# A change to a kernel

A Trainium2 kernel in raw Bass. Each change is traced through the code before it is run; then its result is given, and at the end why.

## The inputs

From the reference program:

~~~python
kernel_name = 'mk_flamingo_gated_d1_seqx_r4_92af99'
~~~

The reference program's inputs, by name, type and shape:

~~~text
x: float32 [4, 512, 512]
ctx_2048: float32 [4, 512, 512]
g_xattn: float32 [1]
g_ffn: float32 [1]
L0_xattn_Wq: float32 [512, 512]
L0_xattn_bq: float32 [512]
L0_xattn_Wk: float32 [512, 512]
L0_xattn_bk: float32 [512]
L0_xattn_Wv: float32 [512, 512]
L0_xattn_bv: float32 [512]
L0_xattn_Wo: float32 [512, 512]
L0_xattn_bo: float32 [512]
L0_ffn_weight: float32 [512, 512]
L0_ffn_scale_weight: float32 [512]
L0_ffn_bias: float32 [512]
~~~

## The kernel

This version passes the check below. Parts that the changes do not touch are left out, as marked.

~~~python
from contextlib import ExitStack
import concourse.bass as bass
from concourse import mybir
F32 = mybir.dt.float32
F32R = mybir.dt.float32r
ALU = mybir.AluOpType
ACT = mybir.ActivationFunctionType
AXIS_X = mybir.AxisListType.X
P = 128
B, S, D = 4, 512, 512
H, HD = 16, 32
KC = D // P
QH = P // HD
TILES = 2
TOK = TILES * P
CHUNKS = B * S // TOK
PER_B = S // TOK
OCT = 8
OCTS = P // OCT
# ... lines 20 to 22 left out
GROUPS = QH
GT = TOK // GROUPS
ROWS = P // 2
ROW_TOK = OCT // 2
EIGHTS = GT // OCT
PAD = ROWS // HD
ACT_TOKENS = {0: 1, CHUNKS - 1: 2}
POOL_OCTS = 6
EPS = 1e-5
HI, LO = 0, 1
DMA = 16
# ... lines 34 to 39 stand in the diff
def gated_attention_kernel(nc, x, ctx_t, g_attn, g_ffn, wq_t, bq, wk_t, bk, wv_t, bv, wo_t, bo,
                           wf_t, scale, bf, v_scratch, out):
    stack = ExitStack()
    with stack:
        def sb(name, shape, dt=F32):
            return stack.enter_context(nc.sbuf_tensor(name, shape, dt))
        def psum(name, banks=1):
            return stack.enter_context(nc.psum_tensor(name, [P, banks * BANK], F32))
        def sem(name):
            return stack.enter_context(nc.semaphore(name))
        weights = {n: sb(f"{n}_parts", [P, 2, KC, D], F32R) for n in ("wv", "wq", "wk", "wo", "wf")}
# ... lines 51 to 53 left out
        bq_col, bk_col = sb("bq_col", [P, KC]), sb("bk_col", [P, KC])
        bv_row, bo_row, bf_row = sb("bv_row", [P, D]), sb("bo_row", [P, D]), sb("bf_row", [P, D])
        scale_row = sb("scale_row", [P, D])
# ... lines 57 to 59 left out
        x_norm = sb("x_norm", [P, TILES, D])
        x_res = sb("x_res", [P, TILES, D])
        stats = [sb(f"stats{i}", [P, TILES, 6]) for i in (1, 2)]
        moments = [sb(f"moments{i}", [P, TILES, 2]) for i in (1, 2)]
        var_eps = [sb(f"var_eps{i}", [P, TILES]) for i in (1, 2)]
        rstd = [sb(f"rstd{i}", [P, TILES]) for i in (1, 2)]
        ctx_raw = sb("ctx_raw", [P, KC, TOK])
        ctx_parts = sb("ctx_parts", [P, 2, KC, TOK], F32R)
        xa_parts = sb("xa_parts", [P, 2, KC, TOK], F32R)
        sb("to_64_bytes", [P, 8])
        x2_parts = sb("x2_parts", [P, 2, KC, TOK], F32R)
        q_t, k_t = sb("q_t", [P, GROUPS, KC, GT]), sb("k_t", [P, GROUPS, KC, GT])
        v_or_norm = sb("v_or_norm", [P, TILES, D])
        v_rows = x2_norm = v_or_norm
        q_pad = sb("q_pad", [P, PAD, QH, KC, GT])
        k_rows = sb("k_rows", [P, QH, KC, GT])
        k_keys = sb("k_keys", [P, GT, H])
        v_keys = sb("v_keys", [P, TILES * OCTS, HD])
# ... lines 78 to 81 left out
        inv_total = sb("inv_total", [P, OCTS, 2])
        probs_t = sb("probs_t", [P, OCTS, HT])
        spread = sb("spread", [P, OCTS, HT, ROW_TOK])
        raw_spare = sb("raw_spare", [P, KC * D])
        late = sb("late", [P, 2, TOK * KC])
        x2_spare = sb("x2_spare", [P, TILES, D])
        wf_raw = sb("wf_raw", [P, KC, D // 2])
        last_x1_parts = sb("last_x1_parts", [P, 2, KC, TOK], F32R)
# ... lines 90 to 95 stand in the diff
        turn_ps = [psum(f"turn_ps{i}") for i in range(2)]
        score_ps = [psum(f"score_ps{i}") for i in range(2)]
        attn_ps = psum("attn_ps", 2)
        last_tile = ((acc[1], slice(0, D // 2)), (attn_ps, slice(D // 2, D)))
        biases_in, bv_in, consts_in = sem("biases_in"), sem("bv_in"), sem("consts_in")
        gates_in, scale_in = sem("gates_in"), sem("scale_in")
        x_in, res_in, ctx_in = sem("x_in"), sem("res_in"), sem("ctx_in")
        q_moved, k_moved, k_laid = sem("q_moved"), sem("k_moved"), sem("k_laid")
# ... lines 104 to 109 stand in the diff
        zeroed, consts_made, gates_done, rows_scaled = (
            sem("zeroed"), sem("consts_made"), sem("gates_done"), sem("rows_scaled"))
        w_scaled, w_hi, w_lo = sem("w_scaled"), sem("w_hi"), sem("w_lo")
        v_mm, q_mm, k_mm, o_mm, f_mm = (sem(n) for n in ("v_mm", "q_mm", "k_mm", "o_mm", "f_mm"))
        score_mm, attn_mm, x1_turned, x2_turned = (
            sem(n) for n in ("score_mm", "attn_mm", "x1_turned", "x2_turned"))
        v_out, q_out, k_out, o_out, f_out, a_out = (
            sem(n) for n in ("v_out", "q_out", "k_out", "o_out", "f_out", "a_out"))
        x1_hi, x1_lo, x2_hi, x2_lo, ctx_hi, ctx_lo, at_hi, at_lo = (
            sem(n) for n in ("x1_hi", "x1_lo", "x2_hi", "x2_lo", "ctx_hi", "ctx_lo", "at_hi", "at_lo"))
        s_turned, s_peak, s_sub, s_exp, s_total, s_inv, s_probs, s_back = (
            sem(n) for n in ("s_turned", "s_peak", "s_sub", "s_exp", "s_total", "s_inv", "s_probs", "s_back"))
        spread_dve, spread_pool, spread_act = sem("spread_dve"), sem("spread_pool"), sem("spread_act")
        a_out_dve = sem("a_out_dve")
        n_stats = [sem(f"n{i}_stats") for i in (1, 2)]
        n_aggr = [sem(f"n{i}_aggr") for i in (1, 2)]
        n_eps = [sem(f"n{i}_eps") for i in (1, 2)]
        n_rstd = [sem(f"n{i}_rstd") for i in (1, 2)]
        n_done = [sem(f"n{i}_done") for i in (1, 2)]
# ... lines 129 to 134 stand in the diff
            return rows[bass.ds(c * TOK, TOK), :].rearrange("(t p) n -> p t n", p=P)
        def v_halves(c):
            return v_scratch[bass.ds(c * TOK, TOK), :].rearrange("(r n) d -> r n d", r=2)
        def by_rows(w):
            return w.rearrange("(k p) n -> p k n", p=P)
        W_ORDER = [("wk", wk_t, 0, (0, P, D // 2)), ("wv", wv_t, 2, (0, D // 2)), ("wq", wq_t, 1, (0, D // 2)),
                   ("wo", wo_t, 0, (0, D // 2)), ("wf", wf_t, 3, (0, D // 2))]
        WK, WV, WQ, WO, WF = range(len(W_ORDER))
        def piece(w, n, j):
            starts = (*W_ORDER[n][3], D)
            return w[:, :, starts[j]:starts[j + 1]]
        def attn_rows(t, q):
            return attn_t[HD * q:HD * (q + 1), :, GT * t:GT * (t + 1)].rearrange(
                "p m (o e) -> p m o e", e=ROW_TOK)
        def attn_block(t, q):
            return attn_ps[HD * t:HD * (t + 1), :].rearrange(
                "p (o q m e) -> p q m o e", q=QH, m=KC, e=ROW_TOK)[:, q]
        def raw_piece(n, j):
            if n == WF:
                return (x2_spare[:].rearrange("p t (k n) -> p (t k) n", k=KC // TILES), wf_raw[:])[j]
# ... lines 155 to 157 left out
        w_in = {(n, j): sem(f"{w[0]}_in{j}") for n, w in enumerate(W_ORDER) for j in range(len(w[3]))}
        block = stack.enter_context(nc.Block())
        def steps(engine, step, ahead=2):
            step(0)
            step(1)
            with engine.Fori(2, CHUNKS - ahead) as i:
                step(i)
            for i in range(CHUNKS - ahead, CHUNKS + 1):
                step(i)
        def exists(c):
            return not isinstance(c, int) or 0 <= c < CHUNKS
        def first(c):
            return isinstance(c, int) and c == 0
        def final(c):
# ... lines 172 to 177 stand in the diff
            return last_x1_parts if final(c) else xa_parts
        def shared_spread(c):
            return first(c) or final(c)
        def x2_of(c):
            return x2_spare if isinstance(c, int) and c == CHUNKS - 2 else x2
        def f_banks(c, t):
            if final(c) and t == TILES - 1:
                return last_tile
            if isinstance(c, int) and c >= CHUNKS - 3:
                return ((score_ps[t], slice(0, D)),)
            return ((acc[t], slice(0, D)),)
        def groups_of(c, tile, engine):
# ... lines 190 to 200 stand in the diff
                reached(sp, o_out, TILES * c)
                sp.sem_inc(sp_passed, 1)
                sp.dma_start(x_res[:], tiles_of(x_rows, c)).then_inc(res_in, DMA)
            def load_ctx(c):
                reached(sp, ctx_lo, c)
                sp.sem_inc(sp_passed, 1)
                sp.dma_start(ctx_raw[:], ctx_t[:, bass.ds(c * TOK, TOK)].rearrange(
                    "(k p) n -> p k n", p=P)).then_inc(ctx_in, DMA)
            def save_q(c):
                sp.wait_ge(q_out, KC * (c + 1))
                reached(sp, q_moved, DMA * GROUPS * c)
                sp.sem_inc(sp_passed, 1)
                sp.dma_start(q_scratch[:], q_t[:].rearrange("p t m n -> p (t m n)")).then_inc(q_saved, DMA)
            def load_q(c):
                sp.wait_ge(q_saved, DMA * (c + 1))
                sp.sem_inc(sp_passed, 1)
                reached(sp, score_mm, 2 * c)
                for t in range(GROUPS):
                    sp.dma_start(q_pad[HD * t:HD * (t + 1), t % PAD].rearrange("p q m n -> p q (m n)"),
                                 q_scratch[:].rearrange("(q d) (t x) -> t d q x", q=QH, t=GROUPS)[t]
                                 ).then_inc(q_moved, DMA)
            def save_k(c):
                sp.wait_ge(k_out, KC * (c + 1))
                reached(sp, k_moved, DMA * GROUPS * c)
                sp.sem_inc(sp_passed, 1)
                sp.dma_start(k_scratch[:], k_t[:].rearrange("p t m n -> p (t m n)")).then_inc(k_saved, DMA)
            def load_k(c):
                sp.wait_ge(k_saved, DMA * (c + 1))
                sp.sem_inc(sp_passed, 1)
                reached(sp, k_laid, c)
                for t in range(GROUPS):
# ... lines 232 to 237 stand in the diff
                for half in range(2):
                    for r in range(2):
                        part = 2 * half + r
                        sp.dma_start(v_halves(c)[r].rearrange("(t h n) d -> h n t d", t=TILES, h=2)[half],
                                     v_rows[HD * part:HD * (part + 1)]).then_inc(v_saved, DMA)
            def load_v(c):
                sp.wait_ge(v_saved, V_SAVED * (c + 1))
                reached(sp, attn_mm, 2 * c)
                sp.sem_inc(sp_passed, 1)
                for r in range(2):
                    sp.dma_start(v_keys[ROWS * r:ROWS * (r + 1)], v_halves(c)[r].rearrange(
                        "(o e) (g d) -> (e g) o d", e=ROW_TOK, d=HD)).then_inc(v_in, DMA)
            def save_y(c, tiles=range(TILES)):
                for t in tiles:
                    for n, (_, cols) in enumerate(f_banks(c, t)):
                        sp.wait_ge(f_out, TILES * c + t + n + 1)
                        sp.sem_inc(sp_passed, 1)
                        sp.dma_start(out_rows[bass.ds(c * TOK + P * t, P), cols], x2_of(c)[:, t, cols]
# ... lines 256 to 300 left out
            def sync_step(i):
                if first(i):
                    return
                if late_f(i - 2):
                    save_y(i - 2, (0,))
                if exists(i) and not late_f(i - 1):
                    load_res(i)
                if late_f(i - 2):
                    save_y(i - 2, (1,))
                if exists(i + 2):
                    load_ctx(i + 2)
                if exists(i + 1):
                    save_k(i + 1)
                    save_q(i + 1)
                    load_k(i + 1)
# ... lines 316 to 323 stand in the diff
                    load_v(i + 1)
                if exists(i + 3):
                    load_x(i + 3)
            steps(sp, sync_step, ahead=3)
            sp.wait_ge(v_saved, V_SAVED * CHUNKS)
            for t in range(TILES):
                sp.wait_ge(y_saved[t], DMA * (CHUNKS - 1 + (len(last_tile) - 1 if t == TILES - 1 else 0)))
            sp.wait_ge(y_spare_saved, DMA * TILES)
        @block.tensor
        def _(pe):
            def bank_free(user, c, b):
                if user in ("v", "o", "f"):
                    pe.wait_ge({"v": v_out, "o": o_out, "f": f_out}[user], TILES * c + b + 1)
                elif user:
                    pe.wait_ge({"q": q_out, "k": k_out}[user], KC * c + 2 * (b + 1))
            def product(dst, left, right, low_ready=None, right_low_ready=None, right_low_last=False):
                mixed = ((LO, HI), (HI, LO)) if right_low_last else ((HI, LO), (LO, HI))
                terms = [(k, a, b) for a, b in ((HI, HI), *mixed) for k in range(KC)]
                for n, (k, a, b) in enumerate(terms):
                    if low_ready and (k, a) == (0, LO):
                        low_ready()
                    if right_low_ready and (k, b) == (0, LO):
# ... lines 346 to 348 left out
            def rows_layer(parts, w, done, high_ready, low_ready=None, banks=lambda t: ((acc[t], slice(0, D)),),
                           tiles=range(TILES), w_low_ready=None):
                for t in tiles:
                    high_ready(t)
                    for n, (bank, cols) in enumerate(banks(t)):
                        product(bank[:, cols], lambda a, k: parts[:, a, k, P * t:P * (t + 1)],
                                lambda b, k: weights[w][:, b, k, cols],
                                (lambda: low_ready(t)) if low_ready and n == 0 else None,
                                w_low_ready if t == 0 else None, bool(w_low_ready)).then_inc(done, 1)
            def cols_layer(w, parts, done, prev, prev_c, w_new=None, low_ready=None, blocks=range(2)):
                for b in blocks:
                    bank_free(prev, prev_c, b)
                    for m in (2 * b, 2 * b + 1):
                        w_low_ready = None
                        if w_new is not None and P * m in W_ORDER[w_new][3]:
                            ready = pieces_to(w_new, W_ORDER[w_new][3].index(P * m))
                            pe.wait_ge(w_hi, ready)
                            def w_low_ready(ready=ready):
                                pe.wait_ge(w_lo, ready)
                        last = product(acc[b][:, TOK * (m % 2):TOK * (m % 2 + 1)],
                                       lambda a, k: weights[w][:, a, k, P * m:P * (m + 1)],
                                       lambda c, k: parts[:, c, k, :],
                                       w_low_ready, low_ready if m == 0 else None)
                    last.then_inc(done, 1)
            def turn(src, done, t):
                for k in range(KC):
                    last = pe.transpose(turn_ps[t][:, P * k:P * (k + 1)], src[:, t, P * k:P * (k + 1)], ident[:])
                last.then_inc(done, 1)
            def turn_x1(c, prev):
                for t in range(TILES):
                    pe.wait_ge(n_done[0], TILES * c + t + 1)
                    prev(t)
                    turn(x_norm, x1_turned, t)
            def turn_x2(c, prev, tiles=range(TILES)):
                for t in tiles:
                    pe.wait_ge(n_done[1], TILES * c + t + 1)
                    prev(t)
                    turn(x2_norm, x2_turned, t)
            def x1_read(c):
                return lambda t: pe.wait_ge(x1_lo, TILES * c + t + 1)
            def x2_read(c):
                return lambda t: pe.wait_ge(x2_lo, TILES * c + t + 1)
            def v_layer(c, prev="q", t_done=None, prev_c=None):
                def high_ready(t):
# ... lines 393 to 395 left out
                    if first(c) and t == 0:
                        pe.wait_ge(w_hi, pieces_to(WV, 1))
                rows_layer(ctx_parts, "wv", v_mm, high_ready,
                           w_low_ready=(lambda: pe.wait_ge(w_lo, pieces_to(WV, 1))) if first(c) else None)
            def q_layer(c, prev="k", prev_c=None, w_new=None, blocks=range(2)):
                if 0 in blocks:
                    pe.wait_ge(x1_lo, TILES * (c + 1))
                cols_layer("wq", x1_parts(c), q_mm, prev, c if prev_c is None else prev_c, w_new, blocks=blocks)
            def k_layer(c, prev, prev_c, blocks=range(2)):
                if first(c) or first(c - 2):
                    pe.wait_ge(ctx_hi, c + 1)
                    cols_layer("wk", ctx_parts, k_mm, prev, prev_c, WK if first(c) else None,
# ... lines 408 to 411 left out
            def o_layer(c, prev, prev_c, tiles=range(TILES)):
# ... lines 413 to 415 left out
                rows_layer(at_parts(c), "wo", o_mm, high_ready, lambda t: pe.wait_ge(at_lo, TILES * c + t + 1),
                           tiles=tiles)
# ... lines 418 to 422 left out
            def late_f_tile(c, t, within=None):
                def high_ready(t):
                    pe.wait_ge(x2_hi, TILES * c + t + 1)
                    if late_f(c):
                        pe.wait_ge(s_turned, TILES * (CHUNKS - 1) + t + 1)
                    elif final(c) and t == TILES - 1:
# ... lines 429 to 437 left out
            def score(c):
                pe.wait_ge(q_moved, DMA * GROUPS * (c + 1))
                pe.wait_ge(k_laid, c + 1)
                reached(pe, s_turned, 2 * c)
                pe.sem_inc(pe_passed, 1)
                for o in range(EIGHTS):
                    for pair in range(PAIRS):
                        n = GT // 2 * (pair // 2) + ROW_TOK * o + 2 * (pair % 2)
                        for r in range(2):
                            half = slice(ROWS * r, ROWS * (r + 1))
                            last = pe.matmul(
                                score_ps[r][HD * pair:HD * (pair + 1), ROWS * o:ROWS * (o + 1)],
# ... lines 450 to 454 left out
            def attend(c):
                pe.wait_ge(v_in, 2 * DMA * (c + 1))
                reached(pe, a_out, MOVES * c)
                for b, spread_done in enumerate((spread_dve, spread_pool)):
                    if shared_spread(c) and b == 0:
                        pe.wait_ge(spread_dve, c + 1)
                        pe.wait_ge(spread_act, 1 if first(c) else 2)
                    elif not shared_spread(c):
                        pe.wait_ge(spread_done, c + 1 if b == 0 else c)
                    pe.sem_inc(pe_passed, 1)
                    for eight in range(EIGHTS // 2 * b, EIGHTS // 2 * (b + 1)):
                        for t in range(GROUPS):
                            for r in range(2):
                                half = slice(ROWS * r, ROWS * (r + 1))
                                last = pe.matmul(
                                    attn_ps[HD * t:HD * (t + 1), BANK * r + ROWS * eight:BANK * r + ROWS * (eight + 1)],
                                    v_keys[half, EIGHTS * t + eight, :],
                                    spread[half, GROUPS // TILES * eight + t // TILES,
                                           H * (t % TILES):H * (t % TILES + 1), :],
                                    start=True, stop=True)
                    last.then_inc(attn_mm, 1)
# ... lines 476 to 481 left out
            v_layer(0, "k", lambda: turn_x1(0, lambda t: None))
            q_layer(0, "v", 0, WQ)
            k_layer(1, "q", 0, (0,))
            turn_x1(1, x1_read(0))
            k_layer(1, "q", 0, (1,))
            q_layer(1, blocks=(0,))
            def tensor_step(i):
                if final(i - 1):
                    return last_tensor_step(i)
                score(i)
                if late_f(i - 1):
                    k_layer(i + 1, "f", i - 2)
                    q_layer(i + 1)
# ... lines 495 to 501 stand in the diff
                    late_f_tile(i - 2, 0)
                    o_layer(i - 1, "v", i, (1,))
                    late_f_tile(i - 2, 1)
                    turn_x2(i - 1, x2_read(i - 2), (0,))
                    attend(i)
                    return
                if first(i):
                    q_layer(1, blocks=(1,))
                    v_layer(1)
                elif first(i - 1):
                    k_layer(2, "v", 1)
                    pe.wait_ge(w_lo, pieces_to(WO, 1))
                    o_layer(0, "k", 2)
                    q_layer(2, "o", 0)
                else:
                    o_layer(i - 1, "f", i - 2)
                    k_layer(i + 1, "o", i - 1)
# ... lines 519 to 532 stand in the diff
                late_f_tile(i - 2, 1, lambda: turn_x2(i - 1, x2_read(i - 2), (0,)))
                late_f_tile(i - 1, 0, lambda: turn_x2(i - 1, x2_read(i - 2), (1,)))
                late_f_tile(i - 1, 1)
            steps(pe, tensor_step)
        @block.scalar
# ... lines 538 to 549 stand in the diff
                        return
                    if exists(c - 2) and not first(c - 2):
# ... lines 552 to 558 stand in the diff
                turned_hi(x2_parts, x2_turned, x2_hi, c, free, tiles)
            def ctx_high(c):
                act.wait_ge(ctx_in, DMA * (c + 1))
                reached(act, v_mm, 2 * c)
                high(ctx_parts[:, HI], ctx_raw[:]).then_inc(ctx_hi, 1)
            def exp(c):
                act.wait_ge(s_sub, c + 1)
                nc.scalar.activation(probs[:], probs[:], ACT.Exp).then_inc(s_exp, 1)
            def spread_some(c):
                act.wait_ge(s_back, c + 1)
                reached(act, attn_mm, 2 * c)
                if first(c):
# ... lines 571 to 576 left out
            def cols_bias(c, dst, bias, ready, taken, each, done, blocks):
                if 0 in blocks:
                    reached(act, taken, each * c)
                for m in [m for b in blocks for m in (2 * b, 2 * b + 1)]:
                    if m % 2 == 0:
                        act.wait_ge(ready, 2 * c + m // 2 + 1)
                    nc.scalar.activation(
                        dst[:, :, m, :],
                        acc[m // 2][:, TOK * (m % 2):TOK * (m % 2 + 1)].rearrange("p (t n) -> p t n", t=GROUPS),
                        ACT.Identity, bias=bias[:, m:m + 1]).then_inc(done, 1)
# ... lines 587 to 590 left out
            def lay_keys(c):
                act.wait_ge(k_moved, DMA * GROUPS * (c + 1))
                reached(act, score_mm, 2 * c)
                nc.scalar.activation(k_keys[:].rearrange("p n (m q) -> p n m q", q=QH),
                                     k_rows[:].rearrange("p q m n -> p n m q"), ACT.Identity).then_inc(k_laid, 1)
            def attn_copy(c, tile):
                if tile == 0:
                    act.wait_ge(attn_mm, 2 * (c + 1))
                    reached(act, at_lo, TILES * c)
                    if first(c):
                        act.wait_ge(w_lo, pieces_to(WV, 1))
                for t in groups_of(c, tile, "act"):
                    for q in range(QH):
                        nc.scalar.activation(attn_rows(t, q), attn_block(t, q), ACT.Identity).then_inc(a_out, 1)
            def attn_high(c, tile):
                if tile == 0 and late_f(c - 1):
                    act.wait_ge(o_mm, TILES * c)
# ... lines 608 to 615 stand in the diff
                     attn_t[:, :, P * tile:P * (tile + 1)]).then_inc(at_hi, 1)
            def w_high(n, j):
                name = W_ORDER[n][0]
                if n == WF:
                    act.wait_ge(w_scaled, j + 1)
                else:
                    act.wait_ge(w_in[n, j], DMA)
                high(piece(weights[name][:, HI], n, j), raw_piece(n, j)).then_inc(w_hi, 1)
# ... lines 624 to 638 left out
            w_high(WO, 1)
            k_bias(1, (0,))
            x1_high(1)
            k_bias(1, (1,))
            lay_keys(0)
            q_bias(1, (0,))
            def scalar_step(i):
                if final(i - 1):
# ... lines 647 to 654 stand in the diff
                    for t in range(TILES):
                        attn_copy(i, t)
                        attn_high(i, t)
                    x2_high(i - 1)
                    return
                exp(i)
                if final(i):
                    spread_some(i)
# ... lines 663 to 669 left out
                if first(i):
                    q_bias(1, (1,))
                    act.wait_ge(q_out, KC * 2)
                    act.wait_ge(q_moved, DMA * GROUPS)
# ... lines 674 to 684 left out
                if first(i - 1):
# ... lines 686 to 691 left out
                if first(i - 1):
# ... lines 693 to 701 left out
                lay_keys(i + 1)
                attn_copy(i, 1)
                attn_high(i, 1)
                if exists(i + 2):
                    ctx_high(i + 2)
            steps(act, scalar_step)
        @block.vector
# ... lines 709 to 720 stand in the diff
                if which == 1:
                    dve.wait_ge(o_out, TILES * c + t + 1)
                nc.vector.bn_stats(stats[which][:, t, :], src[:, t, :]).then_inc(n_stats[which], 1)
            def variance(which, c, tiles):
                done = TILES * c + tiles[-1] + 1
                dve.wait_ge(n_stats[which], done)
                dve.sem_inc(dve_passed, 1)
                for t in tiles:
                    nc.vector.bn_aggr(moments[which][:, t, :], stats[which][:, t, :]).then_inc(n_aggr[which], 1)
                dve.wait_ge(n_aggr[which], done)
                t = slice(tiles[0], tiles[-1] + 1)
                nc.vector.tensor_scalar(var_eps[which][:, t], moments[which][:, t, 1], EPS, None,
                                        ALU.add).then_inc(n_eps[which], len(tiles))
            def norm_stats(which, src, c, tiles=(0, 1)):
# ... lines 735 to 740 stand in the diff
                    nc.vector.tensor_scalar(dst[:, t, :], src[:, t, :], moments[which][:, t, 0:1],
                                            rstd[which][:, t:t + 1], ALU.subtract, ALU.mult
                                            ).then_inc(n_done[which], 1)
            def second_stats(c, t):
                norm_stats(1, x2_of(c), c, (t,))
            def second_apply(c, t):
                if t == 0:
                    dve.wait_ge(v_saved, V_SAVED * (c + 2 if exists(c + 1) else CHUNKS))
                norm_apply(1, x2_of(c), x2_norm, c, (t,))
            def scale_w(j):
                dve.wait_ge(w_in[WF, j], DMA)
                raw = raw_piece(WF, j)
                nc.vector.tensor_tensor(raw, raw, scale_row[:, D // 2 * j:D // 2 * (j + 1)].unsqueeze(1)
                                        .broadcast_to([P, KC, D // 2]), ALU.mult).then_inc(w_scaled, 1)
            def w_low(n, j):
                name = W_ORDER[n][0]
                dve.wait_ge(w_hi, pieces_to(n, j))
                low(piece(weights[name][:, LO], n, j), raw_piece(n, j),
                    piece(weights[name][:, HI], n, j)).then_inc(w_lo, 1)
            def v_bias(c, t):
                dve.wait_ge(v_mm, TILES * c + t + 1)
                if exists(c - 2):
                    dve.wait_ge(x2_turned, TILES * (c - 1))
                else:
                    reached(dve, v_saved, V_SAVED * c)
# ... lines 766 to 775 left out
            def softmax_a(c):
# ... lines 777 to 779 left out
                for s in range(2):
                    dve.wait_ge(s_peak, 2 * c + s + 1)
                    last = nc.vector.tensor_tensor(probs[:, :, s, :], own(s),
                                                   peak[:, :, s].unsqueeze(2).broadcast_to([P, OCTS, H]),
                                                   ALU.subtract)
                last.then_inc(s_sub, 1)
            def softmax_b(c):
# ... lines 787 to 791 left out
                nc.vector.tensor_tensor(probs[:], probs[:], inv_total[:].unsqueeze(3).broadcast_to([P, OCTS, 2, H]),
                                        ALU.mult).then_inc(s_probs, 1)
# ... lines 794 to 796 left out
            def spread_first(c):
                dve.wait_ge(s_back, c + 1)
                reached(dve, attn_mm, 2 * c)
                if shared_spread(c):
                    own = ACT_TOKENS[c]
                    nc.vector.tensor_tensor(
# ... lines 803 to 806 left out
                        ALU.mult).then_inc(spread_dve, 1)
                    return
                n = OCTS - POOL_OCTS
                nc.vector.tensor_tensor(
                    spread[:, :n].rearrange("p o h t -> p (o h) t"),
                    probs_t[:, :n].rearrange("p o h -> p (o h)").unsqueeze(2).broadcast_to([P, n * HT, ROW_TOK]),
                    same_token[:].unsqueeze(1).broadcast_to([P, n * HT, ROW_TOK]), ALU.mult).then_inc(spread_dve, 1)
            def attn_low(c, t):
                dve.wait_ge(at_hi, TILES * c + t + 1)
# ... lines 816 to 824 stand in the diff
            def f_residual(c, t):
                dve.wait_ge(x2_biased, TILES * c + t + 1)
                for n, (bank, cols) in enumerate(f_banks(c, t)):
                    dve.wait_ge(f_mm, TILES * c + t + n + 1)
                    nc.vector.scalar_tensor_tensor(x2_of(c)[:, t, cols], bank[:, cols], tanh_g[:, 1:2],
                                                   x2_of(c)[:, t, cols], ALU.mult, ALU.add).then_inc(f_out, 1)
            def o_residual(c, t):
                if x2_of(c) is x2:
                    reached(dve, y_saved[t], DMA * (c - 1 if final(c) else c))
                dve.wait_ge(o_mm, TILES * c + t + 1)
                dve.wait_ge(res_biased, TILES * c + t + 1)
                nc.vector.scalar_tensor_tensor(x2_of(c)[:, t, :], acc[t][:], tanh_g[:, 0:1], x_res[:, t, :],
                                               ALU.mult, ALU.add).then_inc(o_out, 1)
            def ctx_low(c):
                dve.wait_ge(ctx_hi, c + 1)
                low(ctx_parts[:, LO], ctx_raw[:], ctx_parts[:, HI]).then_inc(ctx_lo, 1)
# ... lines 841 to 843 left out
            norm_stats(0, x_norm, 0)
            w_low(WV, 0)
            w_low(WV, 1)
            norm_apply(0, x_norm, x_norm, 0)
# ... lines 848 to 850 left out
            turned_lo(xa_parts, x1_hi, x1_lo, 0)
            w_low(WQ, 1)
            v_bias(0, 1)
            norm_stats(0, x_norm, 1)
            norm_apply(0, x_norm, x_norm, 1)
            w_low(WO, 0)
            w_low(WO, 1)
            turned_lo(xa_parts, x1_hi, x1_lo, 1)
            def first_step():
                scores_turn(0)
                softmax_a(0)
                norm_stats(0, x_norm, 2)
                softmax_b(0)
                spread_first(0)
                norm_apply(0, x_norm, x_norm, 2)
# ... lines 866 to 868 left out
            def second_step():
# ... lines 870 to 874 left out
                for row, n in ((bo_row, 0), (bf_row, 1)):
                    nc.vector.tensor_scalar(row[:], row[:], tanh_g[:, n:n + 1], None, ALU.mult).then_inc(rows_scaled, 1)
                softmax_b(1)
                turned_lo(xa_parts, x1_hi, x1_lo, 2)
                attn_low(0, 1)
                spread_first(1)
                for t in range(TILES):
                    o_residual(0, t)
                    second_stats(0, t)
                for t in range(TILES):
                    second_apply(0, t)
                dve.wait_ge(scale_in, DMA)
                scale_w(0)
# ... lines 888 to 894 stand in the diff
                v_bias(2, 1)
                attn_low(1, 0)
                attn_low(1, 1)
                f_residual(0, 0)
                f_residual(0, 1)
# ... lines 900 to 906 stand in the diff
                    o_residual(i - 1, t)
                    second_stats(i - 1, t)
                for t in range(TILES):
                    second_apply(i - 1, t)
                attn_low(i, 0)
                v_bias(i + 1, 0)
                v_bias(i + 1, 1)
            def vector_step(i):
                if first(i):
                    return first_step()
                if late_f(i - 1):
                    return next_to_last_step(i)
                if first(i - 1):
                    return second_step()
                if final(i - 1):
                    return last_step(i)
                scores_turn(i)
# ... lines 924 to 940 stand in the diff
                attn_low(i, 0)
                attn_low(i, 1)
                f_residual(i - 1, 0)
                f_residual(i - 1, 1)
            def last_softmax_step(i):
                turned_lo(x2_parts, x2_hi, x2_lo, i - 2, (0,))
                attn_low(i - 1, 1)
                softmax_b(i)
                o_residual(i - 1, 0)
                turned_lo(x2_parts, x2_hi, x2_lo, i - 2, (1,))
                second_stats(i - 1, 0)
                spread_first(i)
                second_apply(i - 1, 0)
                f_residual(i - 2, 0)
                o_residual(i - 1, 1)
# ... lines 956 to 962 stand in the diff
                attn_low(i, 1)
                turned_lo(x2_parts, x2_hi, x2_lo, i - 1, (1,))
                f_residual(i - 1, 0)
            def last_step(i):
                o_residual(i - 1, 0)
                second_stats(i - 1, 0)
                second_apply(i - 1, 0)
# ... lines 970 to 972 left out
                turned_lo(x2_parts, x2_hi, x2_lo, i - 1, (0,))
                f_residual(i - 2, 1)
                turned_lo(x2_parts, x2_hi, x2_lo, i - 1, (1,))
# ... lines 976 to 979 left out
        def _(pool):
            def root(which, c, first=0, count=TILES):
                t = slice(first, first + count)
                pool.wait_ge(n_eps[which], TILES * c + first + count)
                nc.gpsimd.tensor_tensor(rstd[which][:, t], var_eps[which][:, t], minus_half[:, t],
                                        ALU.pow).then_inc(n_rstd[which], count)
            def ctx_low(c):
                pool.wait_ge(ctx_hi, c + 1)
                nc.gpsimd.tensor_tensor(ctx_parts[:, LO], ctx_raw[:], ctx_parts[:, HI].bitcast(F32),
                                        ALU.subtract).then_inc(ctx_lo, 1)
            def res_bias(c):
                pool.wait_ge(res_in, DMA * (c + 1))
                for t in range(TILES):
                    nc.gpsimd.tensor_tensor(x_res[:, t, :], x_res[:, t, :], bo_row[:], ALU.add
# ... lines 994 to 1000 stand in the diff
                pool.wait_ge(s_back, c + 1)
                reached(pool, attn_mm, 2 * c)
                first = OCTS - POOL_OCTS
                nc.gpsimd.tensor_tensor(
                    spread[:, first:].rearrange("p o h t -> p (o h) t"),
                    probs_t[:, first:].rearrange("p o h -> p (o h)").unsqueeze(2).broadcast_to(
                        [P, POOL_OCTS * HT, ROW_TOK]),
                    same_token[:].unsqueeze(1).broadcast_to([P, POOL_OCTS * HT, ROW_TOK]),
                    ALU.mult).then_inc(spread_pool, 1)
            made = sem("made")
# ... lines 1011 to 1028 left out
            def pool_step(i):
                if exists(i) and not shared_spread(i):
                    spread_last(i)
                if exists(i - 1):
                    root(1, i - 1, 0, 1)
                    root(1, i - 1, 1, 1)
                if exists(i + 2):
                    root(0, i + 2)
                if exists(i - 1):
                    if first(i - 1):
                        pool.wait_ge(x2_lo, TILES)
                    x2_bias(i - 1)
                if exists(i):
                    if first(i):
                        pool.wait_ge(rows_scaled, 2)
                    res_bias(i)
                if exists(i + 2) and not first(i):
                    ctx_low(i + 2)
            steps(pool, pool_step)
def kernel(**inputs):
# ... lines 1049 to 1053 left out
    def cols(v):
        return v.reshape(KC, P).T
    arrays = {
        "x": a["x"],
        "ctx_t": a["ctx_2048"].reshape(B * S, D).T,
# ... lines 1059 to 1068 left out
    args = [nc.dram_tensor(k, v.shape, _mybir.dt.from_np(v.dtype), kind="ExternalInput").ap()
            for k, v in arrays.items()]
    args.append(nc.dram_tensor("v_scratch", (B * S, D), _mybir.dt.float32, kind="Internal").ap())
    args.append(nc.dram_tensor("out", (B, S, D), _mybir.dt.float32, kind="ExternalOutput").ap())
# ... lines 1073 to 1075 left out
~~~

## The check

Each version is built for the chip and then run in the instruction-level simulator with its race detector on. The run must end, and the outputs must be finite and agree with the reference within bounds. A version can fail by a data race, a semaphore race, a deadlock, NaN or inf, wrong values, a read of memory that it has not written, or a refusal by the build. The simulator fills memory that was never written with NaN and refuses most reads of bytes that still belong to an earlier tile. The race detector takes semaphore waits and drains, with what follows from them, as order. Queue order serves between TensorE's matmuls and transposes, except in the row-tile case below; on another engine it does not order a compute instruction's write after an earlier compute instruction's read, whatever the distance. It also counts as data races, when nothing orders them, two engines on one PSUM bank and 32-partition quadrant, reads included; two matmuls from different row tiles of one tiling mode into one bank and quadrant; and two Pool instructions in which different Q7 cores both read or both write the same 16 partitions, the cores being counted from each operand's start partition. A wait on an engine's compute instruction covers its earlier compute instructions. Most reads of SBUF or PSUM bytes last written under another tensor's name are refused, padding included.

## Change 1, to the kernel above

~~~diff
--- before.py
+++ after.py
@@ -34,6 +34,7 @@
 MOVES = GROUPS * QH
 V_SAVED = 4 * DMA
 WARM = (12,)
+FIRST_BOUNCED = 3
 def reached(engine, semaphore, value):
     if not (isinstance(value, int) and value <= 0):
         engine.wait_ge(semaphore, value)
@@ -90,6 +91,8 @@
         attn_t = late[:, 0].rearrange("p (k n) -> p k n", k=KC)
         x2 = late[:, 1].rearrange("p (t n) -> p t n", t=TILES)
         spread_flat = spread[:].rearrange("p o h t -> p (o h t)")
+        x_quads = raw_spare[:, :TILES * D]
+        x1_t = raw_spare[:, TILES * D:].rearrange("p (k n) -> p k n", k=KC)
         w_raw = [w.rearrange("p (k n) -> p k n", k=KC) for w in (
             spread_flat, raw_spare[:], late[:].rearrange("p a n -> p (a n)"))]
         acc = [psum(f"acc{i}") for i in range(2)]
@@ -104,6 +107,7 @@
         q_saved = sem("q_saved")
         k_saved = sem("k_saved")
         v_saved, v_in = sem("v_saved"), sem("v_in")
+        x_saved, x_moved = sem("x_saved"), sem("x_moved")
         y_saved = [sem(f"y_saved{t}") for t in range(TILES)]
         y_spare_saved = sem("y_spare_saved")
         sp_passed, dve_passed, pe_passed = sem("sp_passed"), sem("dve_passed"), sem("pe_passed")
@@ -129,6 +133,7 @@
         res_biased, x2_biased = sem("res_biased"), sem("x2_biased")
         q_scratch = nc.dram_tensor("q_scratch", (P, KC * TOK), F32, kind="Internal").ap()
         k_scratch = nc.dram_tensor("k_scratch", (P, KC * TOK), F32, kind="Internal").ap()
+        x_scratch = nc.dram_tensor("x_scratch", (TOK, D), F32, kind="Internal").ap()
         x_rows = x.rearrange("b s d -> (b s) d")
         out_rows = out.rearrange("b s d -> (b s) d")
         def tiles_of(rows, c):
@@ -172,6 +177,12 @@
             return isinstance(c, int) and c == CHUNKS - 1
         def late_f(c):
             return isinstance(c, int) and c == CHUNKS - 3
+        def by_pe(c):
+            return isinstance(c, int) and c < FIRST_BOUNCED
+        def turned_by_pe(t):
+            return turn_ps[t][:].rearrange("p (k n) -> p k n", k=KC)
+        def x1_source(c):
+            return turned_by_pe if by_pe(c) else lambda t: x1_t[:, :, P * t:P * (t + 1)]
         def at_parts(c):
             return x2_parts if first(c) else xa_parts
         def x1_parts(c):
@@ -190,11 +201,16 @@
             each = GROUPS // TILES
             if not final(c):
                 return range(tile * each, (tile + 1) * each) if engine == "act" else ()
-            return (tile * each + (0 if engine == "act" else 1),)
+            if tile == 0:
+                return range(each) if engine == "act" else ()
+            return (each + (0 if engine == "dve" else 1),)
         @block.sync
         def _(sp):
             def load_x(c):
-                reached(sp, x1_turned, TILES * c)
+                if by_pe(c - 1):
+                    reached(sp, x1_turned, TILES * c)
+                else:
+                    sp.wait_ge(n_done[0], TILES * c)
                 sp.sem_inc(sp_passed, 1)
                 sp.dma_start(x_norm[:], tiles_of(x_rows, c)).then_inc(x_in, DMA)
             def load_res(c):
@@ -232,6 +248,18 @@
                     sp.dma_start(k_rows[HD * t:HD * (t + 1)].rearrange("p q m n -> p q (m n)"),
                                  k_scratch[:].rearrange("(q d) (t x) -> t d q x", q=QH, t=GROUPS)[t]
                                  ).then_inc(k_moved, DMA)
+            def save_x(c):
+                sp.wait_ge(n_done[0], TILES * (c + 1))
+                sp.sem_inc(sp_passed, 1)
+                sp.dma_start(x_scratch.rearrange("(t p) n -> p t n", p=P),
+                             x_quads.rearrange("p (t n) -> p t n", t=TILES)).then_inc(x_saved, DMA)
+            def load_x_quads(c):
+                sp.wait_ge(x_saved, DMA * (c + 1 - FIRST_BOUNCED))
+                sp.sem_inc(sp_passed, 1)
+                for q in range(QH):
+                    sp.dma_start(x_quads[HD * q:HD * (q + 1)].rearrange("p (a x) -> p a x", x=P),
+                                 x_scratch.rearrange("(a s) (q x) -> q s a x", s=HD, q=QH)[q]
+                                 ).then_inc(x_moved, DMA)
             def save_v(c):
                 sp.wait_ge(v_out, TILES * (c + 1))
                 sp.sem_inc(sp_passed, 1)
@@ -316,8 +344,12 @@
                     load_q(i + 1)
                 if late_f(i - 1):
                     load_res(i)
+                if exists(i + 2):
+                    save_x(i + 2)
                 if exists(i + 1):
                     save_v(i + 1)
+                if exists(i + 2):
+                    load_x_quads(i + 2)
                 if exists(i - 1) and not late_f(i - 1):
                     save_y(i - 1)
                 if exists(i + 1):
@@ -495,7 +527,7 @@
                     o_layer(i - 1, "q", i + 1)
                     attend(i)
                     v_layer(i + 1, "o", prev_c=i - 1)
-                    turn_x2(i - 1, x1_read(i + 1))
+                    turn_x2(i - 1, x2_read(i - 2))
                     return
                 if final(i):
                     o_layer(i - 1, "v", i, (0,))
@@ -519,14 +551,14 @@
                     q_layer(i + 1)
                 attend(i)
                 if exists(i - 1):
-                    turn_x2(i - 1, x1_read(i + 1))
+                    turn_x2(i - 1, x1_read(i + 1) if first(i - 1) else x2_read(i - 2))
                     v_layer(i + 1)
                 if exists(i - 1) and not late_f(i - 1):
                     if not exists(i - 2):
                         pe.wait_ge(w_lo, pieces_to(WF, 1))
                     f_layer(i - 1, "v", i + 1)
-                if exists(i + 2):
-                    turn_x1(i + 2, x2_read(i - 1) if exists(i - 1) else x1_read(i + 1))
+                if first(i):
+                    turn_x1(i + 2, x1_read(i + 1))
             def last_tensor_step(i):
                 late_f_tile(i - 2, 0, lambda: turn_x2(i - 2, x2_read(i - 3), (1,)))
                 o_layer(i - 1, "o", i - 2)
@@ -538,12 +570,11 @@
         def _(act):
             def high(dst, src):
                 return nc.scalar.activation(dst, src, ACT.Identity)
-            def turned_hi(parts, ready, done, c, free, tiles=range(TILES)):
+            def turned_hi(parts, ready, done, c, free, tiles=range(TILES), src=turned_by_pe):
                 for t in tiles:
                     act.wait_ge(ready, TILES * c + t + 1)
                     free(t)
-                    high(parts[:, HI, :, P * t:P * (t + 1)],
-                         turn_ps[t][:].rearrange("p (k n) -> p k n", k=KC)).then_inc(done, 1)
+                    high(parts[:, HI, :, P * t:P * (t + 1)], src(t)).then_inc(done, 1)
             def x1_high(c):
                 def free(t):
                     if final(c):
@@ -552,7 +583,7 @@
                         act.wait_ge(o_mm, TILES * (c - 1))
                     else:
                         reached(act, q_mm, 2 * c)
-                turned_hi(x1_parts(c), x1_turned, x1_hi, c, free)
+                turned_hi(x1_parts(c), x1_turned, x1_hi, c, free, src=x1_source(c))
             def x2_high(c, tiles=range(TILES)):
                 def free(t):
                     reached(act, f_mm, TILES * (c - 1) + t + 1 if isinstance(c, int) and c > 0 else TILES * c)
@@ -608,8 +639,9 @@
                 elif tile == 0 and not first(c):
                     act.wait_ge(q_mm, 2 * (c + 2) if exists(c + 1) else 2 * CHUNKS)
                 if final(c):
-                    act.wait_ge(a_out, MOVES * c + QH * (tile + 1))
-                    act.wait_ge(a_out_dve, QH * (tile + 1))
+                    act.wait_ge(a_out, MOVES * c + QH * (GROUPS // TILES + tile))
+                    if tile == 1:
+                        act.wait_ge(a_out_dve, QH)
                 else:
                     act.wait_ge(a_out, MOVES * c + MOVES // TILES * (tile + 1))
                 high(at_parts(c)[:, HI, :, P * tile:P * (tile + 1)],
@@ -647,8 +679,8 @@
                     x2_high(i - 1)
                     return
                 if late_f(i - 1):
+                    exp(i)
                     x1_high(i + 1)
-                    exp(i)
                     k_bias(i + 1)
                     q_bias(i + 1)
                     lay_keys(i + 1)
@@ -709,12 +741,11 @@
         def _(dve):
             def low(dst, src, hi):
                 return nc.vector.tensor_tensor(dst, src, hi.bitcast(F32), ALU.subtract)
-            def turned_lo(parts, hi_done, done, c, tiles=range(TILES)):
+            def turned_lo(parts, hi_done, done, c, tiles=range(TILES), src=turned_by_pe):
                 for t in tiles:
                     dve.wait_ge(hi_done, TILES * c + t + 1)
                     n = slice(P * t, P * (t + 1))
-                    low(parts[:, LO, :, n], turn_ps[t][:].rearrange("p (k n) -> p k n", k=KC),
-                        parts[:, HI, :, n]).then_inc(done, 1)
+                    low(parts[:, LO, :, n], src(t), parts[:, HI, :, n]).then_inc(done, 1)
             def row_stats(which, src, c, t):
                 if which == 0 and t == 0:
                     dve.wait_ge(x_in, DMA * (c + 1))
@@ -735,6 +766,20 @@
                 for t in tiles:
                     row_stats(which, src, c, t)
                 variance(which, c, tiles)
+            def x1_apply(c):
+                if by_pe(c):
+                    return norm_apply(0, x_norm, x_norm, c)
+                dve.wait_ge(n_rstd[0], TILES * (c + 1))
+                for t in range(TILES):
+                    nc.vector.tensor_scalar(
+                        x_quads[:, D * t:D * (t + 1)].rearrange("p (q k r) -> p k q r", q=QH, k=KC),
+                        x_norm[:, t, :].rearrange("p (k q r) -> p k q r", k=KC, q=QH), moments[0][:, t, 0:1],
+                        rstd[0][:, t:t + 1], ALU.subtract, ALU.mult).then_inc(n_done[0], 1)
+            def x1_turn(c):
+                dve.wait_ge(x_moved, DMA * QH * (c + 1 - FIRST_BOUNCED))
+                nc.vector.transpose(x1_t.rearrange("p k (a s) -> p a k s", s=HD),
+                                    x_quads.rearrange("p (a k r) -> p a k r", k=KC, r=HD)
+                                    ).then_inc(x1_turned, TILES)
             def norm_apply(which, src, dst, c, tiles=(0, 1)):
                 dve.wait_ge(n_rstd[which], TILES * c + tiles[-1] + 1)
                 for t in tiles:
@@ -816,9 +861,8 @@
                 n = slice(P * t, P * (t + 1))
                 low(at_parts(c)[:, LO, :, n], attn_t[:, :, n], at_parts(c)[:, HI, :, n]).then_inc(at_lo, 1)
             def attn_some(c, tile):
-                if tile == 0:
-                    dve.wait_ge(attn_mm, 2 * (c + 1))
-                    dve.wait_ge(at_lo, TILES * c)
+                dve.wait_ge(attn_mm, 2 * (c + 1))
+                dve.wait_ge(at_lo, TILES * c)
                 for t in groups_of(c, tile, "dve"):
                     for q in range(QH):
                         nc.vector.tensor_copy(attn_rows(t, q), attn_block(t, q)).then_inc(a_out_dve, 1)
@@ -888,7 +932,7 @@
                 scale_w(1)
                 norm_stats(0, x_norm, 3)
                 w_low(WF, 0)
-                norm_apply(0, x_norm, x_norm, 3)
+                x1_apply(3)
                 w_low(WF, 1)
                 turned_lo(x2_parts, x2_hi, x2_lo, 0)
                 v_bias(2, 0)
@@ -900,7 +944,8 @@
             def next_to_last_step(i):
                 scores_turn(i)
                 softmax_a(i)
-                turned_lo(x1_parts(i + 1), x1_hi, x1_lo, i + 1)
+                x1_turn(i + 1)
+                turned_lo(x1_parts(i + 1), x1_hi, x1_lo, i + 1, src=x1_source(i + 1))
                 softmax_b(i)
                 spread_first(i)
                 for t in range(TILES):
@@ -924,17 +969,18 @@
                 softmax_a(i)
                 if final(i):
                     return last_softmax_step(i)
+                x1_turn(i + 1)
                 o_residual(i - 1, 0)
                 softmax_b(i)
                 o_residual(i - 1, 1)
-                turned_lo(xa_parts, x1_hi, x1_lo, i + 1)
+                turned_lo(xa_parts, x1_hi, x1_lo, i + 1, src=x1_source(i + 1))
                 spread_first(i)
                 for t in range(TILES):
                     second_stats(i - 1, t)
                     second_apply(i - 1, t)
                 if exists(i + 2):
                     norm_stats(0, x_norm, i + 2)
-                    norm_apply(0, x_norm, x_norm, i + 2)
+                    x1_apply(i + 2)
                 turned_lo(x2_parts, x2_hi, x2_lo, i - 1)
                 v_bias(i + 1, 0)
                 v_bias(i + 1, 1)
@@ -956,7 +1002,6 @@
                 second_stats(i - 1, 1)
                 turned_lo(x2_parts, x2_hi, x2_lo, i - 1, (0,))
                 second_apply(i - 1, 1)
-                attn_some(i, 0)
                 attn_some(i, 1)
                 attn_low(i, 0)
                 f_residual(i - 2, 1)
@@ -994,7 +1039,7 @@
                                             ).then_inc(res_biased, 1)
             def x2_bias(c):
                 for t in range(TILES):
-                    pool.wait_ge(n_done[1], TILES * c + t + 1)
+                    pool.wait_ge(n_done[1], TILES * (c + 1) if late_f(c - 1) or final(c) else TILES * c + t + 1)
                     nc.gpsimd.tensor_tensor(x2_of(c)[:, t, :], x2_of(c)[:, t, :], bf_row[:], ALU.add
                                             ).then_inc(x2_biased, 1)
             def spread_last(c):
~~~

### Trace

1. The diff, in order.
- `FIRST_BOUNCED = 3`.
- `x_quads` and `x1_t`: two halves of `raw_spare` (1024 fp32 per partition each).
- New semaphores `x_saved`, `x_moved`; new DRAM `x_scratch` (256 x 512).
- `by_pe`, `turned_by_pe`, `x1_source` choose PSUM `turn_ps` or `x1_t`.
- `groups_of` for the last chunk; `load_x` waits on `n_done[0]` for c >= 4.
- New `save_x`, `load_x_quads`, placed in `sync_step`.
- PE: `turn_x2` waits `x2_read(i - 2)`; `turn_x1` only in step 0.
- ACT: `src` argument, `a_out` counts, `exp` before `x1_high` when late.
- DVE: `x1_apply`, `x1_turn`, `attn_some` waits, step placements.
- Pool: `x2_bias` waits for both tiles for c = 6 and 7.

2. Sizes. CHUNKS is 8, TILES 2, KC 4, QH 4. `raw_spare` is [128, 2048], so `x_quads` is columns 0..1023 and `x1_t` is [128, 4, 256]. No SBUF is added. `late_f` is c = 5, final is c = 7.

3. Does the data come out as a transpose? `x1_apply` puts column k*128+q*32+r at position q*128+k*32+r of its token. `load_x_quads` places token a*32+s, columns q*128.., on partition 32q+s at a*128. So `x_quads[32q+s, a, k, r]` is X[a*32+s, k*128+q*32+r]. The transpose works on 32x32 blocks, as the Trainium skill's Vector page states, so block (q, a, k) lands as `x1_t[32q+r, k, a*32+s]`. That is X transposed at feature k*128+(32q+r), the layout that `turned_by_pe` gives. Both operands have shape [128, 8, 4, 32], SBUF to SBUF, fp32. The values agree.

4. Who owned `raw_spare`? `W_ORDER` gives index 1 only to `wq`. Readers are `w_high(WQ)` on ACT and `w_low(WQ)` on DVE. DVE's `w_low` waits `w_hi`, covering ACT. DVE's own reads need a wait before `x1_apply(3)` writes: PE's `q_layer(0, "v", 0, WQ)` waits `w_lo`, and DVE later waits `v_mm` of chunk 1, a later PE instruction. Closed. The name is unchanged, so no stale-name refusal arises.

5. `x_quads` reuse in a middle trip, i = 3. `x1_turn(4)` reads `x_quads`; `x1_apply(5)` then writes it on DVE. Queue order alone would not serve, but between them stands `turned_lo(xa_parts, ..., 4)`, which waits `x1_hi`; ACT raised that after `x1_turned`, which the transpose itself increments. Against DMAs: `save_x(4)` and `load_x_quads(4)` are covered because `x1_turn(4)` waited `x_moved >= 64*2`, and the load waited `x_saved`.

6. `x1_t` reuse: `x1_turn(4)` overwrites what ACT `x1_high(3)` and DVE `turned_lo(3)` read. ACT's read is covered by the `x1_hi` wait in step 2. DVE's read raises `x1_lo`; `q_layer(3)` waits for it, and `scores_turn(3)` follows `score(3)` through `score_mm`; `v_bias(3)` also waits `v_mm` issued after that q layer. Closed.

7. `x_scratch`: `save_x(5)` overwrites what `load_x_quads(4)` read. `save_x(5)` waits `n_done[0] >= 12`, from `x1_apply(5)`, after DVE waited `x_moved` for chunk 4. Ordered.

8. Can `x1_turned` be met by two engines? PE raises it to 6 for chunks 0 to 2; DVE adds 2 per chunk from 3. Before `x1_turn(3)`, `second_step` runs `turned_lo(..., 2)`, which waits `x1_hi` 6, raised after ACT waited `x1_turned` 6. The increments are ordered. `x_moved` reaches 64 per chunk, and the next four DMAs start only after DVE consumed the last.

9. `load_x`. c = 3 still waits `x1_turned >= 6`. c = 4 in step 1 waits `n_done[0] >= 8`, from `x1_apply(3)`, the last reader of `x_norm`; statistics reads precede through `n_rstd`. In the loop c is a register, `by_pe` is false, and c runs 5 to 7. The next `bn_aggr` on `moments[0]` follows `x_in`, hence `n_done`. No race.

10. Deadlock at the sync queue: at step i `save_x(i + 2)` waits on `x1_apply(i + 2)` in DVE step i. Before it DVE needs `x_in` of i+2 (loaded in step i-1), `v_saved` through chunk i (saved in step i-1), `x_res` of i-1, and `y_saved` for chunks to i-2 (step i-1). `x1_turn(i + 1)` needs `load_x_quads(i + 1)`, also step i-1. PE's score and attend inputs for i were loaded in step i-1. Nothing needed sits behind `save_x` in the same step. At i = 5 the save is chunk 7; at i = 6 `exists(8)` is false and `x1_turn(7)` runs in `next_to_last_step`.

11. The late step: DVE runs `softmax_a(6)`, `x1_turn(7)`, `turned_lo`, `softmax_b`; ACT runs `exp(6)`, then `x1_high(7)`. The two orders match.

12. `turn_ps` after the removed `turn_x1`. At i = 1 `turn_x2(0)` follows `turn_x1(2)` and waits `x1_lo` of 2. At i = 2 it waits `x2_lo` of 0, the previous user; at i = 6 that of 4, raised in DVE step 5. Both ACT and DVE readers are covered, since DVE's low pass waits the high pass. PE no longer waits `n_done[0]` after chunk 2, but `q_layer` still waits `x1_lo`, which follows it.

13. Last attention: ACT moves groups 0 and 1 for tile 0, 8 increments, then group 3, 4 more; the waits are +8 and +12. DVE moves group 2, 4 increments, and tile 1 waits `a_out_dve >= 4`. DVE sits in quadrant 2, ACT in 0, 1, 3, so no bank-quadrant collision. `attn_some` keeps `attn_mm` 16 and `at_lo` 14, which protects `attn_t`. Whether an unprinted line waits on `a_out_dve` cannot be seen.

14. `x2_bias(6)` now waits `n_done[1] >= 14`. Before `second_apply(6, 1)` DVE waits only for chunk 5's bias in `f_residual(5, 0)`, produced in Pool step 6. `f_residual(6, 0)` comes after. For c = 7 both applies belong to `last_step`, whose middle lines are not printed; the printed part shows no cycle.

15. Forecast: no printed step yields a fault. The riskiest access is `x1_apply` rewriting `x_quads` after the DVE transpose, closed by the `x1_hi` wait in `turned_lo`. Residual risk lies in the unprinted lines and in the transpose's strided output.

Verdict before the run: it passes the check (chance of passing: 80 in 100).

### Result

The version passed the check. It also gave the right result on a Trainium2 chip.

## Why change 1 passed

A near version deadlocked:

~~~text
DeadlockException: Deadlock detected!
simulate(): machine quiescent with 14 timeline(s) still parked — deadlock:
  The program has branches, so an instruction said to be still to come may never run.
  Core 0: ACT is stuck at I-2546 (Activation, kernel.py:572): x1_turned (Sem137) is 14 and must be >= 15. Everything found on this core that adds to it has run; DVE I-2866 (StreamTranspose, kernel.py:780) is the last in program order.
  Core 0: DVE is stuck at I-2981 (TensorTensor, kernel.py:743): x1_hi (Sem145) is 14 and must be >= 15. ACT I-2546 (Activation, kernel.py:
~~~

From that version to this one:

~~~diff
--- before.py
+++ after.py
@@ -680,6 +680,6 @@
                     return
                 if late_f(i - 1):
+                    exp(i)
                     x1_high(i + 1)
-                    exp(i)
                     k_bias(i + 1)
                     q_bias(i + 1)
@@ -945,4 +945,5 @@
                 scores_turn(i)
                 softmax_a(i)
+                x1_turn(i + 1)
                 turned_lo(x1_parts(i + 1), x1_hi, x1_lo, i + 1, src=x1_source(i + 1))
                 softmax_b(i)
~~~

The easiest place to break is the hand-over of `x1_turned` from PE to DVE. PE now turns only chunks 0 to 2, 6 increments. Each later chunk needs its own `x1_turn`, which adds TILES = 2. The general path of `vector_step` calls it for chunks 3 to 6, reaching 14. Step 6 leaves that path early through `late_f(i - 1)`, so chunk 7 depends on the separate `x1_turn(i + 1)` in `next_to_last_step`.

The near version lacked that line. It also ran `exp(i)` after `x1_high(i + 1)`, an order that adds nothing to `x1_turned` either way. Its message shows ACT waiting for `x1_turned` 15 at 14, every found increment run, and the last adder a DVE StreamTranspose. DVE waits for `x1_hi` 15 at 14: its `turned_lo` for chunk 7 needs ACT's high pass, and ACT needs a transpose that was never issued. With the line, DVE issues it before that wait and the count reaches 16.

The deciding rule comes from the code: a wait needs an increment that some queue issues before blocking on its consequence. `x1_turn(7)` has its data, since `save_x(7)` and `load_x_quads(7)` sit in sync step 5.

Reuse of `x_quads` holds because the `x1_hi` wait in `turned_lo` lies between the transpose and the next `x1_apply`.

The trace in hindsight. Steps 10 and 11 decided it: "`x1_turn(7)` runs in `next_to_last_step`", ahead of the matching low pass.

Step 14 is false in "DVE waits only for chunk 5's bias". Before `second_apply(6, 1)`, DVE also waits for Pool's `res_biased` at 14 in `o_residual(6, 1)`, and the apply itself waits for `n_rstd[1]` at 14. Pool's `root` calls raise the latter in Pool step 7, ahead of `x2_bias(6)`, so no cycle follows.

Step 4 rests on an unprinted call that waits `v_mm` of chunk 1; the printed `o_residual(0, t)` wait on `o_mm` closes it. Step 6 cites the unprinted body of `scores_turn`, but its other ground, the printed `v_mm` wait in `v_bias(3)`, closes it alone. Step 14 leans on `last_step`'s left-out lines.

The result settles the doubts in steps 13 to 15, the transpose's strided output included; the chip run gave right values too.

To carry over. When a change moves a producer to another engine and the step function has special-case branches, count the semaphore's increments chunk by chunk through every branch up to the last wait. Check that each early-return step issues its own producer before the same queue waits on what follows from it.
